# First attention, row-maximum stage: how the vector engine's waits are placed before each max reduction

A Trainium2 kernel in raw Bass, reviewed for correctness before it was run.

## The reference

~~~python
import numpy as np
import jax
import jax.numpy as jnp
def _softmax(x, axis=-1):
    return jax.nn.softmax(x, axis=axis)
def _gelu(x):
    return jax.nn.gelu(x, approximate=True)
def _silu(x):
    return jax.nn.silu(x)
def _sigmoid(x):
    return jax.nn.sigmoid(x)
def _layernorm(x, axis=-1, eps=1e-05):
    m = jnp.mean(x, axis=axis, keepdims=True)
    v = jnp.var(x, axis=axis, keepdims=True)
    return (x - m) / jnp.sqrt(v + eps)
def _scatter_add(tgt, idx, src, axis=0):
    return tgt.at[idx].add(src)
def _segment_sum(src, seg, n):
    return jax.ops.segment_sum(src, seg, n)
kernel_name = 'mk_decoder_postln_d1_seqx_r4_5dc5e0'
def setup_inputs(seed: int=0):
    np.random.seed(seed)
    _w = jnp.asarray
    def _rec_inputs():
        import jax
        import jax.numpy as jnp
        _rk = jax.random.key(seed)
        x = -0.0002928 + 1 * jax.random.normal(jax.random.fold_in(_rk, 1), (4, 512, 256), jnp.float32)
        _lenS = 512 - jax.random.randint(jax.random.fold_in(_rk, 7), (4,), 0, max(1, 512 // 4) + 1, jnp.int32)
        _lenS2 = 512 - jax.random.randint(jax.random.fold_in(_rk, 8), (4,), 0, max(1, 512 // 4) + 1, jnp.int32)
        _ctx_512P = jax.random.normal(jax.random.fold_in(_rk, 11), (4, 16, 128), jnp.float32)
        _ctx_512c = jax.random.dirichlet(jax.random.fold_in(_rk, 511), 0.3 * jnp.ones((16,), jnp.float32), (4, 512))
        _ctx_512t = jnp.einsum('bsk,bkd->bsd', _ctx_512c, _ctx_512P)
        _ctx_512t = _ctx_512t * jax.lax.rsqrt(jnp.mean(jnp.square(_ctx_512t)) + 1e-12) * 0.953939
        ctx_512 = 0.00222621 + 0.99962 * (_ctx_512t + 0.3 * jax.random.normal(jax.random.fold_in(_rk, 611), (4, 512, 128), jnp.float32))
        return (x, ctx_512)
    x, ctx_512 = _rec_inputs()
    def _L0_attn_setup():
        import jax, jax.numpy as jnp
        import numpy as np
        import math
        NUM_BUCKETS = 32
        MAX_DISTANCE = 128
        N_HEAD = 16
        HEAD_DIM = 64
        HIDDEN = 256
        def _rel_buckets(S):
            half = NUM_BUCKETS // 2
            max_exact = half // 2
            coeff = (half - max_exact) / math.log(MAX_DISTANCE / max_exact)
            pos = jnp.arange(S, dtype=jnp.int32)
            rel = pos[None, :] - pos[:, None]
            arel = jnp.abs(rel)
            base = jnp.where(rel > 0, half, 0)
            distant = max_exact + (jnp.log(jnp.maximum(arel, 1).astype(jnp.float32) / max_exact) * coeff).astype(jnp.int32)
            distant = jnp.minimum(distant, half - 1)
            return base + jnp.where(arel < max_exact, arel, distant)
        key = jax.random.key(seed)
        k1, k2, k3, k4 = jax.random.split(key, 4)
        B, S = (2, 512)
        std = 1.0 / math.sqrt(HIDDEN)
        x = jax.random.normal(k1, (B, S, HIDDEN), dtype=jnp.float32)
        emb_weight = jax.random.normal(k2, (NUM_BUCKETS, N_HEAD), dtype=jnp.float32) * 0.5
        qkv_w = jax.random.normal(k3, (3 * N_HEAD * HEAD_DIM, HIDDEN), dtype=jnp.float32) * std
        o_w = jax.random.normal(k4, (HIDDEN, N_HEAD * HEAD_DIM), dtype=jnp.float32) * std
        return {'x': x, 'emb_weight': emb_weight, 'qkv_w': qkv_w, 'o_w': o_w}
    _L0_attn_all = _L0_attn_setup()
    _L0_attn_in = {k: v for k, v in _L0_attn_all.items() if k in ('emb_weight', 'qkv_w', 'o_w')}
    del _L0_attn_all
    def _L0_xattn_setup():
        import jax, jax.numpy as jnp
        import numpy as np
        B, T, TC, C, CC, H = (2, 512, 128, 256, 128, 16)
        D = C // H
        def _heads(t):
            b, l, _ = t.shape
            return t.reshape(b, l, H, D).transpose(0, 2, 1, 3)
        key = jax.random.key(seed)
        ks = jax.random.split(key, 18)
        w = lambda k, i, o: jax.random.normal(k, (i, o), jnp.float32) / np.sqrt(i).astype(np.float32)
        return {'x': jax.random.normal(ks[0], (B, T, C), jnp.float32), 'cross_input': jax.random.normal(ks[1], (B, TC, CC), jnp.float32), 'Wk': w(ks[2], C, C), 'bk': jnp.zeros((C,), jnp.float32), 'Wq': w(ks[3], C, C), 'bq': jnp.zeros((C,), jnp.float32), 'Wv': w(ks[4], C, C), 'bv': jnp.zeros((C,), jnp.float32), 'Wck': w(ks[5], CC, C), 'bck': jnp.zeros((C,), jnp.float32), 'Wcq': w(ks[6], C, C), 'bcq': jnp.zeros((C,), jnp.float32), 'Wcv': w(ks[7], CC, C), 'bcv': jnp.zeros((C,), jnp.float32), 'Wp': w(ks[8], C, C), 'bp': jnp.zeros((C,), jnp.float32)}
    _L0_xattn_all = _L0_xattn_setup()
    _L0_xattn_in = {k: v for k, v in _L0_xattn_all.items() if k in ('Wk', 'bk', 'Wq', 'bq', 'Wv', 'bv', 'Wck', 'bck', 'Wcq', 'bcq', 'Wcv', 'bcv', 'Wp', 'bp')}
    del _L0_xattn_all
    def _L0_ffn_setup():
        import jax, jax.numpy as jnp
        import numpy as np
        D_MODEL = 256
        D_FF = 1024
        N_ZONES = 8
        TOP_K = 3
        ROUTER_H = 64
        BATCH = 16
        SEQ = 512
        key = jax.random.key(seed)
        ks = jax.random.split(key, 8)
        s = lambda *dims: 1.0 / np.sqrt(dims[-2] if len(dims) > 1 else dims[-1])
        x = jax.random.normal(ks[0], (BATCH, SEQ, D_MODEL), dtype=jnp.float32)
        W1 = jax.random.normal(ks[1], (D_MODEL, ROUTER_H), dtype=jnp.float32) / np.sqrt(D_MODEL)
        b1 = jnp.zeros((ROUTER_H,), dtype=jnp.float32)
        W2 = jax.random.normal(ks[2], (ROUTER_H, N_ZONES), dtype=jnp.float32) / np.sqrt(ROUTER_H)
        b2 = jnp.zeros((N_ZONES,), dtype=jnp.float32)
        Wa = jax.random.normal(ks[3], (N_ZONES, D_MODEL, D_FF), dtype=jnp.float32) / np.sqrt(D_MODEL)
        Wb = jax.random.normal(ks[4], (N_ZONES, D_FF, D_MODEL), dtype=jnp.float32) / np.sqrt(D_FF)
        return {'x': x, 'W1': W1, 'b1': b1, 'W2': W2, 'b2': b2, 'Wa': Wa, 'Wb': Wb}
    _L0_ffn_all = _L0_ffn_setup()
    _L0_ffn_in = {k: v for k, v in _L0_ffn_all.items() if k in ('W1', 'b1', 'W2', 'b2', 'Wa', 'Wb')}
    del _L0_ffn_all
    return {'x': x, 'ctx_512': ctx_512, 'L0_attn_emb_weight': _L0_attn_in['emb_weight'], 'L0_attn_qkv_w': _L0_attn_in['qkv_w'], 'L0_attn_o_w': _L0_attn_in['o_w'], 'L0_xattn_Wk': _L0_xattn_in['Wk'], 'L0_xattn_bk': _L0_xattn_in['bk'], 'L0_xattn_Wq': _L0_xattn_in['Wq'], 'L0_xattn_bq': _L0_xattn_in['bq'], 'L0_xattn_Wv': _L0_xattn_in['Wv'], 'L0_xattn_bv': _L0_xattn_in['bv'], 'L0_xattn_Wck': _L0_xattn_in['Wck'], 'L0_xattn_bck': _L0_xattn_in['bck'], 'L0_xattn_Wcq': _L0_xattn_in['Wcq'], 'L0_xattn_bcq': _L0_xattn_in['bcq'], 'L0_xattn_Wcv': _L0_xattn_in['Wcv'], 'L0_xattn_bcv': _L0_xattn_in['bcv'], 'L0_xattn_Wp': _L0_xattn_in['Wp'], 'L0_xattn_bp': _L0_xattn_in['bp'], 'L0_ffn_W1': _L0_ffn_in['W1'], 'L0_ffn_b1': _L0_ffn_in['b1'], 'L0_ffn_W2': _L0_ffn_in['W2'], 'L0_ffn_b2': _L0_ffn_in['b2'], 'L0_ffn_Wa': _L0_ffn_in['Wa'], 'L0_ffn_Wb': _L0_ffn_in['Wb']}
def reference(x, ctx_512, L0_attn_emb_weight, L0_attn_qkv_w, L0_attn_o_w, L0_xattn_Wk, L0_xattn_bk, L0_xattn_Wq, L0_xattn_bq, L0_xattn_Wv, L0_xattn_bv, L0_xattn_Wck, L0_xattn_bck, L0_xattn_Wcq, L0_xattn_bcq, L0_xattn_Wcv, L0_xattn_bcv, L0_xattn_Wp, L0_xattn_bp, L0_ffn_W1, L0_ffn_b1, L0_ffn_W2, L0_ffn_b2, L0_ffn_Wa, L0_ffn_Wb):
    import jax
    import jax.numpy as jnp
    def _L0_attn_ref(x, emb_weight, qkv_w, o_w):
        import jax, jax.numpy as jnp
        import numpy as np
        import math
        NUM_BUCKETS = 32
        MAX_DISTANCE = 128
        N_HEAD = 16
        HEAD_DIM = 64
        HIDDEN = 256
        def _rel_buckets(S):
            half = NUM_BUCKETS // 2
            max_exact = half // 2
            coeff = (half - max_exact) / math.log(MAX_DISTANCE / max_exact)
            pos = jnp.arange(S, dtype=jnp.int32)
            rel = pos[None, :] - pos[:, None]
            arel = jnp.abs(rel)
            base = jnp.where(rel > 0, half, 0)
            distant = max_exact + (jnp.log(jnp.maximum(arel, 1).astype(jnp.float32) / max_exact) * coeff).astype(jnp.int32)
            distant = jnp.minimum(distant, half - 1)
            return base + jnp.where(arel < max_exact, arel, distant)
        B, S, D = x.shape
        qkv = x @ qkv_w.T
        qkv = qkv.reshape(B, S, 3, N_HEAD, HEAD_DIM)
        q = qkv[:, :, 0].transpose(0, 2, 1, 3)
        k = qkv[:, :, 1].transpose(0, 2, 1, 3)
        v = qkv[:, :, 2].transpose(0, 2, 1, 3)
        bias = emb_weight[_rel_buckets(S)]
        bias = bias.transpose(2, 0, 1)[None]
        scale = HEAD_DIM ** (-0.5)
        scores = jnp.einsum('bhqd,bhkd->bhqk', q, k) * scale + bias
        attn = jax.nn.softmax(scores, axis=-1)
        a = jnp.einsum('bhqk,bhkd->bhqd', attn, v)
        a = a.transpose(0, 2, 1, 3).reshape(B, S, N_HEAD * HEAD_DIM)
        return a @ o_w.T
    def _L0_xattn_ref(x, cross_input, Wk, bk, Wq, bq, Wv, bv, Wck, bck, Wcq, bcq, Wcv, bcv, Wp, bp):
        import jax, jax.numpy as jnp
        import numpy as np
        B, T, TC, C, CC, H = (2, 512, 128, 256, 128, 16)
        D = C // H
        def _heads(t):
            b, l, _ = t.shape
            return t.reshape(b, l, H, D).transpose(0, 2, 1, 3)
        scale = np.float32(1.0 / np.sqrt(D))
        q = _heads(x @ Wq + bq)
        k = _heads(x @ Wk + bk)
        v = _heads(x @ Wv + bv)
        att = jnp.einsum('bhqd,bhkd->bhqk', q, k) * scale
        causal = jnp.tril(jnp.ones((T, T), bool))
        att = jnp.where(causal[None, None], att, -jnp.inf)
        y = jnp.einsum('bhqk,bhkd->bhqd', jax.nn.softmax(att, axis=-1), v)
        qc = _heads(x @ Wcq + bcq)
        kc = _heads(cross_input @ Wck + bck)
        vc = _heads(cross_input @ Wcv + bcv)
        attc = jnp.einsum('bhqd,bhkd->bhqk', qc, kc) * scale
        y = y + jnp.einsum('bhqk,bhkd->bhqd', jax.nn.softmax(attc, axis=-1), vc)
        y = y.transpose(0, 2, 1, 3).reshape(x.shape[0], T, C)
        return y @ Wp + bp
    def _L0_ffn_ref(x, W1, b1, W2, b2, Wa, Wb):
        import jax, jax.numpy as jnp
        import numpy as np
        D_MODEL = 256
        D_FF = 1024
        N_ZONES = 8
        TOP_K = 3
        ROUTER_H = 64
        BATCH = 16
        SEQ = 512
        pooled = x.mean(axis=1)
        h = jnp.tanh(pooled @ W1 + b1)
        logits = h @ W2 + b2
        probs = jax.nn.softmax(logits, axis=-1)
        top_p, top_i = jax.lax.top_k(probs, TOP_K)
        top_w = top_p / top_p.sum(axis=-1, keepdims=True)
        onehot = jax.nn.one_hot(top_i, N_ZONES, dtype=x.dtype)
        w = jnp.einsum('bk,bke->be', top_w, onehot)
        zone_outputs = jnp.zeros_like(x)
        for e in range(N_ZONES):
            z = jax.nn.gelu(x @ Wa[e]) @ Wb[e]
            zone_outputs = zone_outputs + z * w[:, e, None, None]
        return x + zone_outputs
    x = _layernorm(x + _L0_attn_ref(x, L0_attn_emb_weight, L0_attn_qkv_w, L0_attn_o_w), axis=-1)
    x = _layernorm(x + _L0_xattn_ref(x, ctx_512, L0_xattn_Wk, L0_xattn_bk, L0_xattn_Wq, L0_xattn_bq, L0_xattn_Wv, L0_xattn_bv, L0_xattn_Wck, L0_xattn_bck, L0_xattn_Wcq, L0_xattn_bcq, L0_xattn_Wcv, L0_xattn_bcv, L0_xattn_Wp, L0_xattn_bp), axis=-1)
    x = _layernorm(x + _L0_ffn_ref(x, L0_ffn_W1, L0_ffn_b1, L0_ffn_W2, L0_ffn_b2, L0_ffn_Wa, L0_ffn_Wb), axis=-1)
    return x
_drawn_inputs = setup_inputs
def setup_inputs(seed=0):
    import zlib
    import numpy as np
    out = dict(_drawn_inputs(seed))
    spreads = {'L0_xattn_bk': (0.0, 2.0),
     'L0_xattn_bq': (0.0, 0.632),
     'L0_xattn_bv': (0.0, 0.1),
     'L0_xattn_bck': (0.0, 2.0),
     'L0_xattn_bcq': (0.0, 0.409),
     'L0_xattn_bcv': (0.0, 0.1),
     'L0_xattn_bp': (0.0, 0.1),
     'L0_ffn_b1': (0.0, 0.386),
     'L0_ffn_b2': (0.0, 0.8)}
    factors = {}
    for name, (base, spread) in spreads.items():
        noise = np.random.default_rng([zlib.crc32(name.encode()), seed]).standard_normal(out[name].shape)
        drawn = base * np.exp(spread * noise) if base else spread * noise
        out[name] = jnp.asarray(drawn.astype(out[name].dtype))
    for name, factor in factors.items():
        out[name] = (out[name] * factor).astype(out[name].dtype)
    return out
~~~

## The kernel before

This version passed the check below.

Parts that the change does not touch are left out, as marked.

~~~python
from contextlib import ExitStack
import numpy as np
import concourse.bass as bass
from concourse import mybir
from concourse.alu_op_type import AluOpType as ALU
ACT = mybir.ActivationFunctionType
AX = mybir.AxisListType
F32, F16, BF16, I32 = mybir.dt.float32, mybir.dt.float16, mybir.dt.bfloat16, mybir.dt.int32
P = 128
B, S, C, CC = 4, 512, 256, 128
NT = S // P
KC = C // P
H1, D1 = 16, 64
PAIRS = H1 // 2
H2, D2 = 16, 16
G2 = 4
GROUPS = H2 // G2
CG = G2 * D2
BUCKETS, MAX_DIST = 32, 128
BAND = 2 * S - P
LINE = 2 * S
E, FF, RH, TOPK = 8, 1024, 64, 3
FT = FF // P
EPS = 1e-5
WS = 16.0
QS = WS * WS
MAXROW = 256.0
SC1 = D1 ** -0.5
SC2 = D2 ** -0.5
DMA = 16
class Linear:
    def __init__(self, turn, per=1, plus=0):
        self.turn, self.per, self.plus = turn, per, plus
    def __add__(self, n):
        return Linear(self.turn, self.per, self.plus + n)
    def __sub__(self, n):
        return self + -n
    def __mul__(self, n):
        return Linear(self.turn, self.per * n, self.plus * n)
    __rmul__ = __mul__
    def value(self):
        v = self.turn * self.per if self.per != 1 else self.turn
        return v + self.plus if self.plus > 0 else v - -self.plus if self.plus < 0 else v
def ds(start, size):
    return bass.ds(start.value() if isinstance(start, Linear) else start, size)
def wait(engine, semaphore, value):
    if isinstance(value, int) and value <= 0:
        return
    engine.wait_ge(semaphore, value.value() if isinstance(value, Linear) else value)
def interleave(parts):
    parts = list(parts)
    while parts:
        for p in list(parts):
            try:
                next(p)
            except StopIteration:
                parts.remove(p)
class Sems:
    def __init__(self, nc, ctx, phase, names):
        for n in names.split():
            self.__dict__[n] = ctx.enter_context(nc.semaphore(f"{phase}_{n}"))
def pipeline(nc, units, body, stages):
    depth = len(stages)
    def slot(t0, t):
        live = []
        for s, stage in enumerate(stages):
            if isinstance(t0, int):
                u = t0 + t - s
                if 0 <= u < units:
                    live.append(stage(u, u % body, u // body))
            else:
                b = (t - s) % body
                turn = Linear(t0) + (t - s) // body
                live.append(stage(turn * body + b, b, turn))
        interleave(live)
    turns = (units - depth + 1) // body
    for t in range(depth - 1):
        slot(0, t)
    with nc.Fori(0, turns) as i:
        for t in range(body):
            slot(i, t + depth - 1)
    for t in range(depth - 1 + turns * body, units + depth - 1):
        slot(0, t)
def layer_norm_tiles(nc, sm, u, x, mv, st, rs, out):
    for t in range(NT):
        nc.vector.bn_stats(st[:, t, :], x[t]).then_inc(sm.ln_s, 1)
    wait(nc.vector, sm.ln_s, NT * u + NT)
    for t in range(NT):
        nc.vector.bn_aggr(mv[:, t, :], st[:, t, :]).then_inc(sm.ln_g, 1)
    wait(nc.vector, sm.ln_g, NT * u + NT)
    nc.vector.tensor_scalar(rs[:, 0, :], mv[:, :, 1], EPS, None, ALU.add).then_inc(sm.ln_v, 1)
    wait(nc.scalar, sm.ln_v, 2 * u + 1)
    nc.scalar.activation(rs[:, 1, :], rs[:, 0, :], ACT.Sqrt).then_inc(sm.ln_a, 1)
    wait(nc.vector, sm.ln_a, u + 1)
    nc.vector.reciprocal(rs[:, 2, :], rs[:, 1, :]).then_inc(sm.ln_v, 1)
    wait(nc.vector, sm.ln_v, 2 * u + 2)
    for t in range(NT):
        last = nc.vector.tensor_scalar(out[t], x[t], mv[:, t, 0:1], rs[:, 2, t:t + 1], ALU.subtract, ALU.mult)
        last.then_inc(sm.ln_o, 1)
def transpose_phase(nc, name, x_acc, ident, norm, xT16=None, xT32=None):
    with ExitStack() as ctx:
        def sb(n, shape, dt=F32):
            return ctx.enter_context(nc.sbuf_tensor(f"{name}_{n}", shape, dt))
        sm = Sems(nc, ctx, name, "ln_s ln_g ln_v ln_a ln_o pe hi out")
        mv, st, rs = sb("mv", [P, NT, 2]), sb("st", [P, NT, 6]), sb("rs", [P, 3, NT])
        xp = [ctx.enter_context(nc.psum_tensor(f"{name}_xp{k}", [P, S], F32)) for k in range(KC)]
        for b in range(B):
            if norm:
                x = [x_acc[:, ds(b * (NT * C) + t * C, C)] for t in range(NT)]
                layer_norm_tiles(nc, sm, b, x, mv, st, rs, x)
                wait(nc.tensor, sm.ln_o, NT * b + NT)
            wait(nc.tensor, sm.out, KC * b)
            for k in range(KC):
                for t in range(NT):
                    mm = nc.tensor.transpose(xp[k][:, t * P:(t + 1) * P],
                                             x_acc[:, ds(b * (NT * C) + t * C + k * P, P)], ident[:, :])
                mm.then_inc(sm.pe, 1)
                wait(nc.scalar, sm.pe, KC * b + k + 1)
                if xT16 is not None:
                    hi, lo = xT16
                    h = hi[:, k, ds(b * S, S)]
                    nc.scalar.activation(h, xp[k][:, :], ACT.Copy).then_inc(sm.hi, 1)
                    wait(nc.vector, sm.hi, KC * b + k + 1)
                    nc.vector.tensor_tensor(lo[:, k, ds(b * S, S)], xp[k][:, :], h, ALU.subtract).then_inc(sm.out, 1)
                else:
                    nc.scalar.activation(xT32[:, k, ds(b * S, S)], xp[k][:, :], ACT.Copy).then_inc(sm.out, 1)
        nc.all_engine_barrier()
def attention_1(nc, io, x_acc, xhi, xlo, ident, lines32, lines16, copies32, copies16):
    with ExitStack() as ctx:
        def sb(n, shape, dt=F32):
            return ctx.enter_context(nc.sbuf_tensor(f"a1_{n}", shape, dt))
        def bank(n):
            return ctx.enter_context(nc.psum_tensor(f"a1_{n}", [P, 512], F32))
        sm = Sems(nc, ctx, "a1", "pe_a act_a dve_a dma_a pe_b dve_b pe_rows act_rows pe_s dve_s act_s pool_p "
                                 "pe_sum dve_r pe_o pe_r act_r dve_at pe_op dve_acc bias wl wsa wsb cst wo first rest rbias0 rbias1")
        whi, wlo = sb("whi", [P, KC, 3 * H1 * D1], F16), sb("wlo", [P, KC, 3 * H1 * D1], F16)
        wo = sb("wo", [P, PAIRS, C])
        ones = sb("ones", [P, 1])
        tile = sb("tile", [P, 2 * 2 * BAND])
        rtile = [sb(f"rtile{h}", [P, BAND], F16) for h in range(2)]
        nat = [sb(f"nat{p}", [P, 4, S], F16) for p in range(2)]
        q1 = [sb(f"q1{b}", [P, 2, S], F16) for b in range(B)]
        k1 = [sb(f"k1{b}", [P, 2, S], F16) for b in range(B)]
        q2 = [sb(f"q2{b}", [D1 + 2, 2, S], F16) for b in range(B)]
        k2 = [sb(f"k2{b}", [D1 + 2, 2, S], F16) for b in range(B)]
        v = [sb(f"v{b}", [P, NT, P]) for b in range(B)]
        junk = [sb(f"junk{p}", [P, S], F16) for p in range(2)]
        mx = [sb(f"mx{p}", [P, NT, 2]) for p in range(2)]
        sbias = [sb(f"sbias{k}", [P, S]) for k in range(4)]
        pt = [[sb(f"pt{p}{h}", [P, NT, S]) for h in range(2)] for p in range(2)]
        ps = [[sb(f"ps{p}{h}", [P, S]) for h in range(2)] for p in range(2)]
        r = [sb(f"r{p}", [P, 2, NT]) for p in range(2)]
        rsb = sb("rsb", [P, S])
        at = [sb(f"at{p}", [P, S]) for p in range(2)]
        bank_a, bank_rows, bank_p, bank_o = bank("a"), bank("rows"), bank("p"), bank("o")
        bank_m, bank_s = [bank(f"m{k}") for k in range(2)], [bank(f"s{k}") for k in range(2)]
        for h in range(H1):
            for line, copies in ((lines32, copies32), (lines16, copies16)):
                src = bass.AP(line.tensor, h * LINE, [[0, P], [1, LINE]])
                nc.scalar.dma_start(copies[h], src).then_inc(sm.first if h < 2 else sm.rest, DMA)
        W3 = 3 * H1 * D1
        wst = [pt[p][h][:, :, :].rearrange("p a b -> p (a b)") for p in range(2) for h in range(2)]
        half = W3 // 2
        for k in range(KC):
            for j in range(2):
                nc.sync.dma_start(wst[2 * k + j][:, 0:half], io["qkv_wT"][k * P:(k + 1) * P, j * half:(j + 1) * half]
                                  ).then_inc(sm.wl, DMA)
        nc.sync.dma_start(wo[:, :, :], io["o_wT"].rearrange("(h p) c -> p h c", p=P)).then_inc(sm.wo, DMA)
        for b in range(B):
            nc.sync.dma_start(k2[b][D1:D1 + 2, :, :], io["select1"]).then_inc(sm.cst, DMA)
        nc.gpsimd.memset(ones[:, :], 1.0).then_inc(sm.cst, 1)
        wait(nc.scalar, sm.wl, DMA * 4)
        for k in range(KC):
            for j in range(2):
                n = 2 * k + j
                w, h, l = wst[n][:, 0:half], whi[:, k, j * half:(j + 1) * half], wlo[:, k, j * half:(j + 1) * half]
                nc.scalar.activation(h, w, ACT.Copy, scale=WS).then_inc(sm.wsa, 1)
                wait(nc.vector, sm.wsa, n + 1)
                nc.vector.scalar_tensor_tensor(l, w, WS, h, ALU.mult, ALU.subtract).then_inc(sm.wsb, 1)
        wait(nc.tensor, sm.wsb, 4)
        wait(nc.tensor, sm.wo, DMA)
        wait(nc.tensor, sm.cst, DMA * B + 1)
        wait(nc.scalar, sm.wsb, 4)
        def half_of_ring(turn):
            return (turn.value() if isinstance(turn, Linear) else turn) % 2 * (2 * BAND)
        def load_bias(turn):
            wait(nc.sync, sm.dve_s, 8 * B * turn - 8 * B)
            wait(nc.sync, sm.bias, 2 * DMA * turn)
            copied(turn)
            for h in range(2):
                nc.sync.dma_start(tile[:, ds(half_of_ring(turn) + h * BAND, BAND)], band(copies32, turn, h)
                                  ).then_inc(sm.bias, DMA)
        def load_rbias(turn, h):
            wait(nc.sync, sm.dve_b, 8 * B * turn - (0 if h else NT))
            copied(turn)
            nc.sync.dma_start(rtile[h][:, :], band(copies16, turn, h)).then_inc((sm.rbias0, sm.rbias1)[h], DMA)
        def copied(turn):
            if isinstance(turn, int) and turn == 0:
                wait(nc.sync, sm.first, 2 * 2 * DMA)
            else:
                wait(nc.sync, sm.rest, 2 * (H1 - 2) * DMA)
        def band(copies, turn, h):
            start = (turn * 2 + h) * (P * LINE) + P - 1
            start = start.value() if isinstance(start, Linear) else start
            return bass.AP(copies.tensor, start, [[LINE - 1, P], [1, BAND]])
        def project(u, b, turn):
            n = nat[b % 2]
            def proj_qk(part):
                col = part * H1 * D1
                steps = [(w, x, k) for k in range(KC) for w, x in ((whi, xhi), (wlo, xhi), (whi, xlo))]
                for i, (w, x, k) in enumerate(steps):
                    mm = nc.tensor.matmul(bank_a[:, :], w[:, k, ds(turn * P + col, P)], x[:, k, b * S:(b + 1) * S],
                                          start=i == 0, stop=i == len(steps) - 1)
                mm.then_inc(sm.pe_a, 1)
            def evacuate(part):
                wait(nc.scalar, sm.pe_a, 3 * u + 1 + part)
                if part == 0:
                    wait(nc.scalar, sm.pe_b, 8 * u - 8)
                    wait(nc.scalar, sm.dma_a, 12 * DMA * u - 12 * DMA)
                nc.scalar.activation(n[:, 2 * part, :], bank_a[:, :], ACT.Copy).then_inc(sm.act_a, 1)
                wait(nc.vector, sm.act_a, 3 * u + 1 + part)
                nc.vector.tensor_tensor(n[:, 2 * part + 1, :], bank_a[:, :], n[:, 2 * part, :], ALU.subtract
                                        ).then_inc(sm.dve_a, 1)
                if part == 0:
                    wait(nc.sync, sm.pe_s, 8 * u - 8 * B + 8)
                    wait(nc.sync, sm.dma_a, 12 * DMA * u)
                wait(nc.sync, sm.dve_a, 2 * u + 1 + part)
                for h in range(2):
                    hi, lo = n[h * D1:(h + 1) * D1, 2 * part, :], n[h * D1:(h + 1) * D1, 2 * part + 1, :]
                    if part == 0:
                        moves = ((q1[b][0:D1, h, :], hi), (q1[b][D1:P, h, :], lo), (q2[b][0:D1, h, :], hi))
                    else:
                        moves = ((k1[b][0:D1, h, :], hi), (k1[b][D1:P, h, :], hi), (k2[b][0:D1, h, :], lo))
                    for dst, src in moves:
                        nc.sync.dma_start(dst, src).then_inc(sm.dma_a, DMA)
            wait(nc.tensor, sm.act_a, 3 * u)
            proj_qk(0)
            yield
            evacuate(0)
            yield
            wait(nc.tensor, sm.dve_a, 2 * u + 1)
            proj_qk(1)
            yield
            evacuate(1)
            yield
            wait(nc.tensor, sm.dve_a, 2 * u + 2)
            for t in range(NT):
                steps = [(x, w, k) for k in range(KC) for x, w in ((xhi, whi), (xhi, wlo), (xlo, whi))]
                for i, (x, w, k) in enumerate(steps):
                    mm = nc.tensor.matmul(bank_a[:, t * P:(t + 1) * P], x[:, k, b * S + t * P:b * S + (t + 1) * P],
                                          w[:, k, ds(turn * P + 2 * H1 * D1, P)], start=i == 0, stop=i == len(steps) - 1)
                if t == 1:
                    yield
            mm.then_inc(sm.pe_a, 1)
            yield
            wait(nc.scalar, sm.pe_a, 3 * u + 3)
            wait(nc.scalar, sm.pe_o, u - B + 1)
            nc.scalar.activation(v[b][:, :, :].rearrange("p a b -> p (a b)"), bank_a[:, :], ACT.Copy, scale=1 / WS
                                 ).then_inc(sm.act_a, 1)
            yield
        def maxima(u, b, turn):
            n = nat[b % 2]
            wait(nc.tensor, sm.act_a, 3 * u + 2)
            wait(nc.vector, sm.pe_rows, u - 1)
            for j in range(9):
                if j < 8:
                    h, qb = divmod(j, NT)
                    wait(nc.tensor, sm.dve_b, 8 * u + j - 1)
                    nc.tensor.matmul(bank_m[j % 2][:, :], n[h * D1:(h + 1) * D1, 0, qb * P:(qb + 1) * P],
                                     n[h * D1:(h + 1) * D1, 2, :], start=True, stop=True).then_inc(sm.pe_b, 1)
                if j > 0:
                    h, qb = divmod(j - 1, NT)
                    if b == 0 and qb == 0:
                        wait(nc.vector, (sm.rbias0, sm.rbias1)[h], DMA * turn + DMA)
                    wait(nc.vector, (sm.rbias0, sm.rbias1)[h], DMA)
                    wait(nc.vector, sm.pe_b, 8 * u + j)
                    off = S - P - qb * P
                    nc.vector.tensor_tensor_reduce(junk[(j - 1) % 2][:, :], bank_m[(j - 1) % 2][:, :],
                                                   rtile[h][:, off:off + S], 1.0, -3e38, ALU.add, ALU.max,
                                                   mx[b % 2][:, qb, h:h + 1]).then_inc(sm.dve_b, 1)
                    if b == B - 1 and qb == NT - 1 and not (isinstance(turn, int) and turn + 1 >= PAIRS):
                        load_rbias(turn + 1, h)
                yield
        def scores(u, b, turn):
            if b == 1 and not (isinstance(turn, int) and turn + 1 >= PAIRS):
                load_bias(turn + 1)
            wait(nc.tensor, sm.dve_b, 8 * u + 8)
            wait(nc.tensor, sm.act_rows, 2 * u)
            for qb in range(NT):
                mm = nc.tensor.transpose(bank_rows[0:2, qb * P:(qb + 1) * P], mx[b % 2][:, qb, :], ident[:, :])
            mm.then_inc(sm.pe_rows, 1)
            yield
            wait(nc.scalar, sm.pe_rows, u + 1)
            wait(nc.scalar, sm.dma_a, 12 * DMA * u + 12 * DMA)
            for h in range(2):
                nc.scalar.activation(q2[b][D1:D1 + 2, h, :], bank_rows[0:2, :], ACT.Copy, scale=-1 / MAXROW
                                     ).then_inc(sm.act_rows, 1)
            yield
            wait(nc.tensor, sm.dma_a, 12 * DMA * u + 12 * DMA)
            wait(nc.tensor, sm.act_rows, 2 * u + 2)
            wait(nc.scalar, sm.pe_o, u - 1)
            wait(nc.scalar, sm.pool_p, 6 * u - 6)
            wait(nc.gpsimd, sm.pe_sum, u - 1)
            for j in range(10):
                if j < 8:
                    h, kb = divmod(j, NT)
                    wait(nc.tensor, sm.dve_s, 8 * u + j - 1)
                    nc.tensor.matmul(bank_s[j % 2][:, :], k1[b][:, h, kb * P:(kb + 1) * P], q1[b][:, h, :],
                                     start=True, stop=False)
                    nc.tensor.matmul(bank_s[j % 2][:, :], k2[b][:, h, kb * P:(kb + 1) * P], q2[b][:, h, :],
                                     start=False, stop=True).then_inc(sm.pe_s, 1)
                if 1 <= j < 9:
                    h, kb = divmod(j - 1, NT)
                    wait(nc.vector, sm.pe_s, 8 * u + j)
                    wait(nc.vector, sm.act_s, 8 * u + j - 4)
                    if b == 0 and j == 1:
                        wait(nc.vector, sm.bias, 2 * DMA * turn + 2 * DMA)
                    off = half_of_ring(turn) + h * BAND + S - P - kb * P
                    sbuf = sbias[(j - 1) % 4]
                    nc.vector.tensor_tensor(sbuf[:, :], bank_s[(j - 1) % 2][:, :], tile[:, ds(off, S)], ALU.add
                                            ).then_inc(sm.dve_s, 1)
                if j >= 2:
                    h, kb = divmod(j - 2, NT)
                    wait(nc.scalar, sm.dve_s, 8 * u + j - 1)
                    nc.scalar.activation(pt[b % 2][h][:, kb, :], sbias[(j - 2) % 4][:, :], ACT.Exp, scale=SC1 / QS
                                         ).then_inc(sm.act_s, 1)
                    if kb > 0:
                        s, n = ps[b % 2][h], 3 * h + kb - 1
                        wait(nc.gpsimd, sm.act_s, 8 * u + j - 1)
                        if kb > 1:
                            wait(nc.gpsimd, sm.pool_p, 6 * u + n)
                        nc.gpsimd.tensor_tensor(s[:, :], pt[b % 2][h][:, 0, :] if kb == 1 else s[:, :],
                                                pt[b % 2][h][:, kb, :], ALU.add).then_inc(sm.pool_p, 1)
                yield
        def outputs(u, b, turn):
            p = b % 2
            wait(nc.tensor, sm.pool_p, 6 * u + 6)
            wait(nc.tensor, sm.dve_acc, 2 * u)
            for h in range(2):
                for qb in range(NT):
                    mm = nc.tensor.matmul(bank_p[:, h * NT + qb:h * NT + qb + 1], ps[p][h][:, qb * P:(qb + 1) * P],
                                          ones[:, :], start=True, stop=True)
            mm.then_inc(sm.pe_sum, 1)
            yield
            wait(nc.vector, sm.pe_sum, u + 1)
            nc.vector.reciprocal(r[p][:, :, :].rearrange("p a b -> p (a b)"), bank_p[:, 0:2 * NT]).then_inc(sm.dve_r, 1)
            wait(nc.tensor, sm.act_s, 8 * u + 8)
            wait(nc.tensor, sm.dve_at, u)
            for kb in range(NT):
                for h in range(2):
                    mm = nc.tensor.matmul(bank_o[h * D1:(h + 1) * D1, :], v[b][:, kb, h * D1:(h + 1) * D1],
                                          pt[p][h][:, kb, :], start=kb == 0, stop=kb == NT - 1)
                if kb == NT - 1:
                    mm.then_inc(sm.pe_o, 1)
                yield
            wait(nc.tensor, sm.dve_r, u + 1)
            for h in range(2):
                for qb in range(NT):
                    mm = nc.tensor.matmul(bank_p[h * D1:(h + 1) * D1, qb * P:(qb + 1) * P],
                                          r[p][:, h, qb:qb + 1].to_broadcast([P, D1]), ident[:, :], start=True, stop=True)
            mm.then_inc(sm.pe_r, 1)
            yield
            wait(nc.scalar, sm.pe_r, u + 1)
            wait(nc.scalar, sm.dve_at, u)
            nc.scalar.activation(rsb[:, :], bank_p[:, :], ACT.Copy).then_inc(sm.act_r, 1)
            yield
            wait(nc.vector, sm.act_r, u + 1)
            wait(nc.vector, sm.pe_o, u + 1)
            nc.vector.tensor_tensor(at[p][:, :], bank_o[:, :], rsb[:, :], ALU.mult).then_inc(sm.dve_at, 1)
            yield
            for i in range(2):
                if i == 0:
                    wait(nc.tensor, sm.dve_at, u + 1)
                else:
                    wait(nc.tensor, sm.dve_acc, 2 * u + 1)
                for t in range(2):
                    tt = 2 * i + t
                    mm = nc.tensor.matmul(bank_p[:, t * C:(t + 1) * C], at[p][:, tt * P:(tt + 1) * P],
                                          wo[:, ds(turn, 1), :].rearrange("p a c -> p (a c)"), start=True, stop=True)
                mm.then_inc(sm.pe_op, 1)
                yield
                wait(nc.vector, sm.pe_op, 2 * u + i + 1)
                o = (b * NT + 2 * i) * C
                nc.vector.tensor_tensor(x_acc[:, o:o + 2 * C], bank_p[:, :], x_acc[:, o:o + 2 * C], ALU.add
                                        ).then_inc(sm.dve_acc, 1)
                yield
        load_rbias(0, 0)
        load_rbias(0, 1)
        load_bias(0)
        pipeline(nc, PAIRS * B, B, [project, maxima, scores, outputs])
        nc.all_engine_barrier()
def context_transposed(nc, io, ident, chi, clo):
    with ExitStack() as ctx:
        raw = ctx.enter_context(nc.sbuf_tensor("ctx_raw", [P, B * NT, CC], F32))
        banks = [ctx.enter_context(nc.psum_tensor(f"ctx_p{k}", [P, S], F32)) for k in range(2)]
        sm = Sems(nc, ctx, "ctx", "ld pe hi lo")
        nc.sync.dma_start(raw[:, :, :], io["ctx"].rearrange("b (t p) c -> p (b t) c", p=P)).then_inc(sm.ld, DMA)
        wait(nc.tensor, sm.ld, DMA)
        for b in range(B):
            wait(nc.tensor, sm.lo, b - 1)
            for t in range(NT):
                mm = nc.tensor.transpose(banks[b % 2][:, t * P:(t + 1) * P], raw[:, b * NT + t, :], ident[:, :])
            mm.then_inc(sm.pe, 1)
            wait(nc.scalar, sm.pe, b + 1)
            h = chi[:, b * S:(b + 1) * S]
            nc.scalar.activation(h, banks[b % 2][:, :], ACT.Copy).then_inc(sm.hi, 1)
            wait(nc.vector, sm.hi, b + 1)
            nc.vector.tensor_tensor(clo[:, b * S:(b + 1) * S], banks[b % 2][:, :], h, ALU.subtract).then_inc(sm.lo, 1)
        nc.all_engine_barrier()
QK_AT, CQK_AT = 0, KC * GROUPS * P
V_AT = CQK_AT + (KC + 1) * GROUPS * P
W2 = V_AT + (KC + 1) * C
def attention_2(nc, io, x_acc, xhi, xlo, chi, clo, ident, y):
    with ExitStack() as ctx:
        def sb(n, shape, dt=F32):
            return ctx.enter_context(nc.sbuf_tensor(f"a2_{n}", shape, dt))
        def bank(n):
            return ctx.enter_context(nc.psum_tensor(f"a2_{n}", [P, 512], F32))
        sm = Sems(nc, ctx, "a2", "pe_a act_a dve_a dma_a pe_b dve_b pe_rows act_rows pe_s act_s pe_o act_o pe_t "
                                 "dve_r dve_y dve_sum ld cst zero wsa wsb bias")
        whi, wlo = sb("whi", [P, W2], F16), sb("wlo", [P, W2], F16)
        braw, bias = sb("braw", [P, 2, GROUPS]), sb("bias", [P, 2, GROUPS])
        tri_k, tri_q, identb = sb("tri_k", [P, P], BF16), sb("tri_q", [P, P], BF16), sb("identb", [P, P], BF16)
        nat = [sb(f"nat{p}", [P, 4, S], F16) for p in range(2)]
        q1 = [sb(f"q1{b}", [P, 2, S], F16) for b in range(B)]
        q2 = [sb(f"q2{b}", [CG + G2, 2, S], F16) for b in range(B)]
        k1 = [sb(f"k1{b}", [P, 2 * G2, S], F16) for b in range(B)]
        k2 = [sb(f"k2{b}", [CG + G2, 2 * G2, S], F16) for b in range(B)]
        v = [sb(f"v{b}", [P, 2 * NT * G2, 2 * D2]) for b in range(B)]
        mx = [sb(f"mx{p}", [P, 2 * NT, G2]) for p in range(2)]
        pt = [sb(f"pt{k}", [P, G2, S]) for k in range(2)]
        osb = [sb(f"osb{x}", [P, S]) for x in range(2)]
        r = [sb(f"r{x}", [P, NT * G2]) for x in range(2)]
        ys = [sb(f"ys{x}", [P, NT * G2, D2]) for x in range(2)]
        bank_a, bank_rows = bank("a"), bank("rows")
        bank_m, bank_s, bank_o = ([bank(f"{n}{k}") for k in range(2)] for n in "mso")
        raw = [pt[k][:, :, :].rearrange("p a b -> p (a b)")[:, 0:W2 // 2] for k in range(2)]
        for k in range(2):
            nc.sync.dma_start(raw[k], io["w2"][:, k * (W2 // 2):(k + 1) * (W2 // 2)]).then_inc(sm.ld, DMA)
        nc.sync.dma_start(braw[:, :, :], io["b2"]).then_inc(sm.ld, DMA)
        for dst, name in ((tri_k, "tri_k"), (tri_q, "tri_q"), (identb, "identb")):
            nc.sync.dma_start(dst[:, :], io[name]).then_inc(sm.cst, DMA)
        for b in range(B):
            nc.gpsimd.memset(k1[b][:, :, :], 0.0).then_inc(sm.zero, 1)
            nc.vector.memset(k2[b][0:CG, :, :], 0.0).then_inc(sm.zero, 1)
            nc.gpsimd.memset(v[b][:, :, D2:], 1.0).then_inc(sm.zero, 1)
            nc.sync.dma_start(k2[b][CG:, :, :], io["select2"]).then_inc(sm.cst, DMA)
        wait(nc.scalar, sm.ld, 3 * DMA)
        for k in range(2):
            part = slice(k * (W2 // 2), (k + 1) * (W2 // 2))
            nc.scalar.activation(whi[:, part], raw[k], ACT.Copy, scale=WS).then_inc(sm.wsa, 1)
            wait(nc.vector, sm.wsa, k + 1)
            nc.vector.scalar_tensor_tensor(wlo[:, part], raw[k], WS, whi[:, part], ALU.mult, ALU.subtract
                                           ).then_inc(sm.wsb, 1)
        nc.vector.tensor_scalar(bias[:, :, :], braw[:, :, :], WS, None, ALU.mult).then_inc(sm.bias, 1)
        wait(nc.tensor, sm.wsb, 2)
        wait(nc.tensor, sm.cst, (3 + B) * DMA)
        wait(nc.scalar, sm.wsb, 2)
        wait(nc.scalar, sm.bias, 1)
        wait(nc.vector, sm.bias, 1)
        wait(nc.sync, sm.zero, 3 * B)
        MOVES = 2 * (3 + 3 * G2)
        def project(u, b, turn):
            n = nat[b % 2]
            xs = slice(b * S, (b + 1) * S)
            def product(out, parts):
                steps = [s for wh, wl, xh, xl in parts for s in ((wh, xh), (wl, xh), (wh, xl))]
                for i, (w, x) in enumerate(steps):
                    mm = nc.tensor.matmul(out, w, x, start=i == 0, stop=i == len(steps) - 1)
                return mm
            def weights(at, width, k):
                w = ds(turn * width + at + k * GROUPS * width, width)
                return whi[:, w], wlo[:, w]
            def evacuate(x):
                wait(nc.scalar, sm.pe_a, 3 * u + 1 + x)
                if x == 0:
                    wait(nc.scalar, sm.dma_a, MOVES * DMA * u - MOVES * DMA)
# ... lines 478 to 629 left out
def output_2(nc, io, x_acc, ident, y):
    with ExitStack() as ctx:
        def sb(n, shape):
            return ctx.enter_context(nc.sbuf_tensor(f"o2_{n}", shape, F32))
        sm = Sems(nc, ctx, "o2", "ld vb yb pe_t act_t pe_p dve_p")
        wp, rows, vb, yt = sb("wp", [P, KC, C]), sb("rows", [P, 3, C]), sb("vb", [P, C]), sb("yt", [P, KC, S])
        tb = [ctx.enter_context(nc.psum_tensor(f"o2_t{k}", [P, S], F32)) for k in range(KC)]
        pb = [ctx.enter_context(nc.psum_tensor(f"o2_p{k}", [P, 2, C], F32)) for k in range(2)]
# ... lines 638 to 676 left out
def router(nc, io, x_acc, wbc, chosen):
    with ExitStack() as ctx:
        def sb(n, shape):
            return ctx.enter_context(nc.sbuf_tensor(f"rt_{n}", shape, F32))
# ... lines 681 to 689 left out
        bank = ctx.enter_context(nc.psum_tensor("rt_bank", [P, 512], F32))
# ... lines 691 to 761 left out
def experts(nc, io, x_acc, xhi, xlo, wbc, chosen):
    with ExitStack() as ctx:
        def sb(n, shape, dt=F32):
            return ctx.enter_context(nc.sbuf_tensor(f"ex_{n}", shape, dt))
        sm = Sems(nc, ctx, "ex", "ld0 ld1 ld2 hi lo pe_up act_h hh hl pe_down acc")
        arrived = (sm.ld0, sm.ld1, sm.ld2)
        HALF = KC * FF
# ... lines 769 to 774 left out
        up = [ctx.enter_context(nc.psum_tensor(f"ex_up{k}", [P, S], F32)) for k in range(4)]
        down = [ctx.enter_context(nc.psum_tensor(f"ex_down{k}", [P, C], F32)) for k in range(4)]
        CUTS = 4
        CUT = 2 * HALF // CUTS
# ... lines 779 to 846 left out
def norm_and_store(nc, x_acc, out):
    with ExitStack() as ctx:
        sm = Sems(nc, ctx, "ns", "ln_s ln_g ln_v ln_a ln_o st")
        mv = ctx.enter_context(nc.sbuf_tensor("ns_mv", [P, NT, 2], F32))
        st = ctx.enter_context(nc.sbuf_tensor("ns_st", [P, NT, 6], F32))
        rs = ctx.enter_context(nc.sbuf_tensor("ns_rs", [P, 3, NT], F32))
# ... lines 853 to 862 left out
def prelude(nc, io, x_acc, ident, lines32, lines16):
    with ExitStack() as ctx:
        sm = Sems(nc, ctx, "pre", "ld pe ev st")
        emb = ctx.enter_context(nc.sbuf_tensor("pre_emb", [BUCKETS, H1], F32))
        hot = ctx.enter_context(nc.sbuf_tensor("pre_hot", [BUCKETS, 2 * LINE], F32))
        l32 = ctx.enter_context(nc.sbuf_tensor("pre_l32", [H1, LINE], F32))
        l16 = ctx.enter_context(nc.sbuf_tensor("pre_l16", [H1, LINE], F16))
        pl = [ctx.enter_context(nc.psum_tensor(f"pre_pl{k}", [H1, S], F32)) for k in range(4)]
# ... lines 871 to 887 left out
def decoder_layer(nc, io, out, upto=9):
    nc.disable_value_cache = True
    lines32 = nc.dram_tensor("lines32", (H1, LINE), F32, kind="Internal").ap()
    lines16 = nc.dram_tensor("lines16", (H1, LINE), F16, kind="Internal").ap()
    copies32 = nc.dram_tensor("copies32", (H1, P, LINE), F32, kind="Internal").ap()
    copies16 = nc.dram_tensor("copies16", (H1, P, LINE), F16, kind="Internal").ap()
    with ExitStack() as ctx:
        x_acc = ctx.enter_context(nc.sbuf_tensor("x_acc", [P, B * NT * C], F32))
        ident = ctx.enter_context(nc.sbuf_tensor("ident", [P, P], F32))
        prelude(nc, io, x_acc, ident, lines32, lines16)
        with ExitStack() as halves:
            xhi = halves.enter_context(nc.sbuf_tensor("xhi", [P, KC, B * S], F16))
            xlo = halves.enter_context(nc.sbuf_tensor("xlo", [P, KC, B * S], F16))
# ... lines 901 to 903 left out
            if upto >= 2:
                transpose_phase(nc, "t2", x_acc, ident, norm=True, xT16=(xhi, xlo))
                with ExitStack() as second:
                    chi = second.enter_context(nc.sbuf_tensor("chi", [P, B * S], F16))
                    clo = second.enter_context(nc.sbuf_tensor("clo", [P, B * S], F16))
                    context_transposed(nc, io, ident, chi, clo)
                    y = second.enter_context(nc.sbuf_tensor("y", [P, B * NT, C], F32))
                    attention_2(nc, io, x_acc, xhi, xlo, chi, clo, ident, y)
                    output_2(nc, io, x_acc, ident, y)
        if upto >= 3:
            with ExitStack() as third:
                xhi = third.enter_context(nc.sbuf_tensor("xhi3", [P, KC, B * S], F16))
                xlo = third.enter_context(nc.sbuf_tensor("xlo3", [P, KC, B * S], F16))
                wbc = third.enter_context(nc.sbuf_tensor("wbc", [P, B * TOPK], F32))
                chosen = third.enter_context(nc.sbuf_tensor("chosen", [1, B * TOPK], I32))
# ... lines 919 to 922 left out
        else:
            with nc.semaphore("done") as done:
# ... lines 925 to 978 left out
def kernel(**inputs):
# ... lines 980 to 983 left out
    io = {k: nc.dram_tensor(f"in_{k}", a.shape, mybir.dt.from_np(a.dtype), kind="ExternalInput").ap()
          for k, a in arrays.items()}
    out = nc.dram_tensor("out", (B, S, C), F32, kind="ExternalOutput").ap()
# ... lines 987 to 990 left out
~~~

## The change

The row-maximum stage of the first attention makes the vector engine wait for a score matmul, then add the relative bias and take the row maximum in one `tensor_tensor_reduce`. The change drops a bias-semaphore wait that was repeated on every step and whose value had long been reached. It puts a one-element `memset` of a scratch tile named `carrier` between the `pe_b` wait and the reduction, so that this small instruction carries the wait. The reduction then follows it in the vector queue, and the mathematics is untouched.

~~~diff
--- before.py
+++ after.py
@@ -135,8 +135,9 @@
                                  "pe_sum dve_r pe_o pe_r act_r dve_at pe_op dve_acc bias wl wsa wsb cst wo first rest rbias0 rbias1")
         whi, wlo = sb("whi", [P, KC, 3 * H1 * D1], F16), sb("wlo", [P, KC, 3 * H1 * D1], F16)
         wo = sb("wo", [P, PAIRS, C])
         ones = sb("ones", [P, 1])
+        carrier = sb("carrier", [1, 1])
         tile = sb("tile", [P, 2 * 2 * BAND])
         rtile = [sb(f"rtile{h}", [P, BAND], F16) for h in range(2)]
         nat = [sb(f"nat{p}", [P, 4, S], F16) for p in range(2)]
         q1 = [sb(f"q1{b}", [P, 2, S], F16) for b in range(B)]
@@ -271,10 +272,10 @@
                 if j > 0:
                     h, qb = divmod(j - 1, NT)
                     if b == 0 and qb == 0:
                         wait(nc.vector, (sm.rbias0, sm.rbias1)[h], DMA * turn + DMA)
-                    wait(nc.vector, (sm.rbias0, sm.rbias1)[h], DMA)
                     wait(nc.vector, sm.pe_b, 8 * u + j)
+                    nc.vector.memset(carrier[:, :], 0.0)
                     off = S - P - qb * P
                     nc.vector.tensor_tensor_reduce(junk[(j - 1) % 2][:, :], bank_m[(j - 1) % 2][:, :],
                                                    rtile[h][:, off:off + S], 1.0, -3e38, ALU.add, ALU.max,
                                                    mx[b % 2][:, qb, h:h + 1]).then_inc(sm.dve_b, 1)
~~~

## The check

The check is the build for the chip, then a run in the instruction-level simulator with its race detector on. The run must end, and the outputs must be finite and agree with the reference within bounds. The ways it can end:

A. it passes
B. a data race: two accesses to the same memory (SBUF, PSUM or DRAM) that nothing orders, a PSUM bank conflict among them
C. a semaphore race: a wait that different increments can meet, or an increment or clear that is not ordered with a wait and can change what the wait sees
D. deadlock or hang: instructions wait on each other for ever, whether the build finds the cycle, the simulator stops, or the run times out
E. NaN or inf turns up in an output or on the way
F. wrong values: finite, but they differ from the reference by more than the check allows
G. a read of memory that was never written or still holds another tile's data, or an access out of bounds
H. the build refuses the kernel: no space, an operand or instruction that the hardware rules do not allow, or a check of the builder such as low-precision accumulation
I. the chip stops the program with an error

## The review, before the run

**The removed wait on rbias0/rbias1.** It asked only for `DMA`, the first load. The wait that matters remains: `if b == 0 and qb == 0: wait(..., DMA * turn + DMA)`.
- `pipeline` runs `maxima` for u=0,1 in the prologue. The loop runs b=2,3 of turn i and then b=0,1 of turn i+1, for seven turns. The epilogue runs u=30,31.
- Every turn therefore meets b=0 first on the vector queue, for both values of h, and the later b values inherit that order.
- The next load into `rtile[h]` waits in `load_rbias` for `dve_b` at 8·B·turn, less NT for h=0. That is the last reduction that reads the tile. Safe.

**bank_m.** The matmul increments `pe_b`, and the vector waits for `8 * u + j`. That wait now sits in front of the memset, and the reduction follows on the same queue, so it still starts after the matmul. The PE reuses a bank after `dve_b` reaches `8 * u + j - 1`, and the reduction still makes that increment. Safe.

**Counts.** The memset has no `then_inc`, so `dve_b` still rises by eight per unit. No wait value changes and no wait is added, so no new cycle can form.

**junk and mx.** `junk` is only ever written, and only by the vector engine, yet it has two buffers.
- Reduction i waits for matmul i, and matmul i waited for reductions up to i-2.
- The rewrite of `junk[i % 2]` therefore comes after a known completion of its previous writer.
- `mx[b % 2]` is covered by the `pe_rows` wait at `u - 1`.

**carrier.** This is the place that deserves the least trust. It is one [1, 1] tile, written on every step by `nc.vector.memset(carrier[:, :], 0.0)`, and the write signals no semaphore.
- The next write of the same bytes is the next step's memset. Take u=0, in the slot where only `project` and `maxima` run.
- Step j=1 waits for pe_b ≥ 1, then issues memset 0 and reduction 0.
- Step j=2 waits for pe_b ≥ 2, which is matmul 1. Matmul 1 itself waited for `8*0 + 1 - 1 = 0`, so for nothing.
- Memset 1 is therefore issued with no evidence that memset 0 has completed.
- In steady state, memset i+1 knows that reductions up to i-1 finished. Memset i was issued after reduction i-1, so it is not covered.
- Waits in `scores` or `outputs` may order some pairs by chance, but they are absent in this prologue slot.

What remains is queue order on one engine. The rest of the kernel does not rely on that for vector data. `layer_norm_tiles` waits on its own semaphores, and the two `junk` buffers match exactly the lag of two that the handshake proves. A detector that counts completion only through semaphores sees two unordered writes of `carrier`. The values are both zero and nobody reads them, so the numbers cannot suffer. If the detector accepts in-order writes by one engine, the version passes.

**Space.** The tiles of this phase, with `x_acc`, `ident`, `xhi` and `xlo`, come to about 190,600 bytes per partition. The Trainium skill's SBUF page gives about 208 KiB usable, so four more bytes fit, even with padding.

**Shapes and engine rules.** A float32 memset of one SBUF element is an ordinary vector operation. The reduction's operands, its `off` slices and its dtypes are unchanged.

**Uninitialised reads and numerics.** `carrier` is never read. The maxima, the exponent shift and the sums are computed as before.

**End of phase.** The last reductions increment `dve_b` after the last memset on the same queue, and `nc.all_engine_barrier()` precedes reuse of the memory. Safe.

Chances: A 0.31, B 0.61, C 0.01, D 0.02, E 0.005, F 0.01, G 0.005, H 0.025, I 0.005.

Forecast: B

## The result

The version failed with a data race.

~~~text
RaceCondition: Single-core race (core 0)
WRITE(a1_carrier) without proper synchronization with prior op WRITE(a1_carrier) which is DVE instruction #16, but this WRITE is only synchronized with DVE instructions through #14.
Prior Instruction I-311 : DVE Memset wait:S[a1_pe_b]>=1 out=[dt.float32@a1_carrier_set:[[1, 1], [1, 1]]] mode=Const constant=0 
Current Instruction I-323 : DVE Memset wait:S[a1_pe_b]>=2 out=[dt.float32@a1_carrier_set:[[1, 1], [1, 1]]] mode=Const constant=0 
~~~

## The repair

A later version passed the same check. Against the failing version:

~~~diff
--- before.py
+++ after.py
@@ -130,19 +130,19 @@
         def sb(n, shape, dt=F32):
             return ctx.enter_context(nc.sbuf_tensor(f"a1_{n}", shape, dt))
         def bank(n):
             return ctx.enter_context(nc.psum_tensor(f"a1_{n}", [P, 512], F32))
         sm = Sems(nc, ctx, "a1", "pe_a act_a dve_a dma_a pe_b dve_b pe_rows act_rows pe_s dve_s act_s pool_p "
                                  "pe_sum dve_r pe_o pe_r act_r dve_at pe_op dve_acc bias wl wsa wsb cst wo first rest rbias0 rbias1")
         whi, wlo = sb("whi", [P, KC, 3 * H1 * D1], F16), sb("wlo", [P, KC, 3 * H1 * D1], F16)
         wo = sb("wo", [P, PAIRS, C])
         ones = sb("ones", [P, 1])
-        carrier = sb("carrier", [1, 1])
+        carrier = sb("carrier", [1, 4])
         tile = sb("tile", [P, 2 * 2 * BAND])
         rtile = [sb(f"rtile{h}", [P, BAND], F16) for h in range(2)]
         nat = [sb(f"nat{p}", [P, 4, S], F16) for p in range(2)]
         q1 = [sb(f"q1{b}", [P, 2, S], F16) for b in range(B)]
         k1 = [sb(f"k1{b}", [P, 2, S], F16) for b in range(B)]
         q2 = [sb(f"q2{b}", [D1 + 2, 2, S], F16) for b in range(B)]
         k2 = [sb(f"k2{b}", [D1 + 2, 2, S], F16) for b in range(B)]
         v = [sb(f"v{b}", [P, NT, P]) for b in range(B)]
         junk = [sb(f"junk{p}", [P, S], F16) for p in range(2)]
@@ -268,19 +268,19 @@
                     h, qb = divmod(j, NT)
                     wait(nc.tensor, sm.dve_b, 8 * u + j - 1)
                     nc.tensor.matmul(bank_m[j % 2][:, :], n[h * D1:(h + 1) * D1, 0, qb * P:(qb + 1) * P],
                                      n[h * D1:(h + 1) * D1, 2, :], start=True, stop=True).then_inc(sm.pe_b, 1)
                 if j > 0:
                     h, qb = divmod(j - 1, NT)
                     if b == 0 and qb == 0:
                         wait(nc.vector, (sm.rbias0, sm.rbias1)[h], DMA * turn + DMA)
                     wait(nc.vector, sm.pe_b, 8 * u + j)
-                    nc.vector.memset(carrier[:, :], 0.0)
+                    nc.vector.memset(carrier[:, j % 4:j % 4 + 1], 0.0)
                     off = S - P - qb * P
                     nc.vector.tensor_tensor_reduce(junk[(j - 1) % 2][:, :], bank_m[(j - 1) % 2][:, :],
                                                    rtile[h][:, off:off + S], 1.0, -3e38, ALU.add, ALU.max,
                                                    mx[b % 2][:, qb, h:h + 1]).then_inc(sm.dve_b, 1)
                     if b == B - 1 and qb == NT - 1 and not (isinstance(turn, int) and turn + 1 >= PAIRS):
                         load_rbias(turn + 1, h)
                 yield
         def scores(u, b, turn):
             if b == 1 and not (isinstance(turn, int) and turn + 1 >= PAIRS):
~~~

## Which parts matter

Each of these was run through the same check:

- only the part of the repair at lines 139 to 139 (from `carrier = sb("carrier", [1, 1])`) of the failing version: failed with a data race, as before
- only the part of the repair at lines 277 to 277 (from `nc.vector.memset(carrier[:, :], 0.0)`) of the failing version: was refused by the build ("IndexError: slice (Some(1), Some(2), None) for dimension 1 is out of range [0, 1] for [1, 1] /   line 78, in pipeline: slot(0, t) /   line 75, in slot: interleave(live)")

## Why

**The fault.** The change adds `carrier = sb("carrier", [1, 1])` and writes it on every step with `nc.vector.memset(carrier[:, :], 0.0)`. Every step writes the same four bytes. The memset increments no semaphore, so within this stage a later vector instruction that does increment one has to prove it complete.

**How the message comes about.** The message shows a memset waiting for `a1_pe_b` at 1, then one waiting at 2. The wait is `wait(nc.vector, sm.pe_b, 8 * u + j)`, so these are u=0 with j=1 and j=2.

1. At j=0 the tensor engine issues the first matmul, and at j=1 the second. Their waits are `wait(nc.tensor, sm.dve_b, 8 * u + j - 1)`, that is -1 and 0. The helper `wait` drops any plain `int` that is not positive, so neither matmul waits for a reduction.
2. At j=1 the vector queue receives the first memset and then the first reduction. Only the reduction increments `dve_b`.
3. At j=2 the vector engine waits for `pe_b` at 2. The second matmul satisfies that without any reduction having ended. The second memset then writes `carrier` with no proof that the first has finished.

`project` for u=1 runs in the same slot and does not close the gap.
- Before the second matmul, the last vector work the tensor engine has waited for is `dve_a` at 2, from u=0.
- The first evacuation of u=1 follows that work in the vector queue, and then comes the first memset.
- This agrees with "synchronized with DVE instructions through #14" against a prior instruction #16.
- The absolute numbers depend on lines left out, so they are not counted here.

**It is not special to the prologue.** Step j waits for a matmul that itself waited for `8 * u + j - 2` reductions. So step j knows that the reduction of step j-2 ended, and with it the memset ahead of it in the queue. This handshake tells it nothing of step j-1. The `maxima` handshake therefore lags by two, while `carrier` had one slot. `junk`, written by the same reductions, has two.

**The repair.** It widens the tile to `[1, 4]` and writes `carrier[:, j % 4:j % 4 + 1]`.
- Within a unit, a slot is written again four steps later, which is beyond the lag of two.
- Across units, step 1 of unit u+1 writes slot 1, last written by step 5 of unit u. Its matmul waited for `8 * (u + 1) - 1`, so seven of the eight reductions of unit u had ended.

The partial runs show that both lines are needed. With the wide tile alone, `carrier[:, :]` still writes every element on every step, and the race stays. With the new index alone, element 1 of a one-element row is out of range and the build refuses.

The repair is a real cure of the ordering: each rewrite of an element now follows a proved completion of the previous one. By the same arithmetic two slots, `[1, 2]` with `j % 2`, should be enough (not run).

**What has nothing to do with it.** The dropped `rbias` wait for a constant `DMA` is not restored by the repair, and the repaired version passes. No wait value changes in the repair.

**Not settled.** The runs do not show whether the checker would have reported other pairs of steps later in the loop, since the message names one pair.

## On a chip

Wrong results would not be expected from this fault, because both writes store 0.0 and no line reads `carrier`; this rests on the code. The Trainium skill's VectorE page says that the drain between vector instructions is no data-visibility fence and measures stale same-engine reads after writes, but it gives no measurement for a write after a write.

## The review in hindsight

The forecast was right, and so was the cause. The deciding step was "Matmul 1 itself waited for `8*0 + 1 - 1 = 0`, so for nothing", followed by "Memset 1 is therefore issued with no evidence that memset 0 has completed." That is the very pair in the message: waits on `pe_b` at 1 and 2. The review read the lag of two from the handshake and saw it matched by the two `junk` buffers; that lag also explains why the repair works.

One gap remains. The review named the slot "where only `project` and `maxima` run" but ruled out only the waits of `scores` and `outputs`. It never traced those of `project`, which could have ordered the pair through `dve_a`. The code closes this: the tensor engine's `wait(nc.tensor, sm.dve_a, 2 * u + 1)` for u=1 comes after the second matmul in queue order. The vector instruction that it covers also precedes the first memset.

## What to carry to other kernels

A scratch write added only to carry a wait is still a write, even if nobody reads it and it always stores the same value. Work out how many steps back the existing semaphores prove completion, give the scratch at least that many slots, and check every rewrite of a slot, across units too. Here the proof lagged by two: one slot raced and four passed. When cutting a buffer into slots, change both the shape and the index, since neither half alone passed.
